# A change to a kernel

A Trainium2 kernel in raw Bass. Each change is traced through the code before it is run; then its result is given, and at the end why.

## The kernel

This version passes the check below. Parts that the changes do not touch are left out, as marked.

~~~python
from contextlib import ExitStack
import concourse.bass as bass
from concourse import mybir
ALU = mybir.AluOpType
ACT = mybir.ActivationFunctionType
F32 = mybir.dt.float32
F32R = mybir.dt.float32r
BF16 = mybir.dt.bfloat16
I32 = mybir.dt.int32
U32 = mybir.dt.uint32
AX_X = mybir.AxisListType.X
# ... lines 12 to 17 stand in the diff
    E = gate_w.shape[0]
    HD = 16
    KD = D // P
    TT = T // P
    NT = B * TT
    PAIRS = P // (2 * HD)
    KB = 64
    NKB = T // KB
    TILES = KD * NKB * PAIRS
    BLOCKS = KD * NKB
    BANKS = 4
    RING = 4
# ... lines 30 to 33 left out
    assert SCALE == 0.25 and KD == 2 and NKB == 8 and TT == 4 and E == 8 and B >= 3
    ROW = D + 4
    ID, MEAN, VAR, RSTD = D, D + 1, D + 2, D + 3
    REGION = B * T + P
    SLOTS = 8
    STEPS = -(-(NT + E) // SLOTS)
# ... lines 40 to 59 stand in the diff
    def natural(v):
        return v.rearrange("p (kb i) -> p kb i", i=KB)
    def split_order(v, j):
        if PROJ[j][0] == "k":
# ... lines 64 to 69 stand in the diff
            return es.enter_context(nc.semaphore(name))
        x_ring = sb("x_ring", [P, 4 * TT, D])
        ctx_in = sb("ctx_in", [P, TT, D])
        xhat = sb("xhat", [P, TT, D])
        ctxT = sb("ctxT", [P, KD, T])
        xhatT = sb("xhatT", [P, KD, T])
        split = sb("split", [P, 4, 2, T], F32R)
        kstack = [sb(f"kstack{h}", [P, PAIRS, 2, T], F32R) for h in range(KD)]
        qstack = [sb(f"qstack{h}", [P, PAIRS, T], F32R) for h in range(KD)]
        v_rows = sb("v_rows", [P, 2, NKB, 2 * PAIRS, 2 * HD])
        v_scaled = sb("v_scaled", [P, RING, PAIRS, 2 * HD])
        probs = sb("probs", [P, RING, PAIRS, T])
        neg_max = sb("neg_max", [P, RING, PAIRS])
        z_sum = sb("z_sum", [P, RING, PAIRS])
        z_inv = sb("z_inv", [P, RING, PAIRS])
        attnT = sb("attnT", [P, KD, T])
        wq = sb("wq", [P, KD, D])
        wk = sb("wk", [P, KD, D])
        wv = sb("wv", [P, KD, D])
        wo = sb("wo", [P, KD, D])
        bq = sb("bq", [P, KD])
        bk = sb("bk", [P, KD])
        bv_all = sb("bv_all", [P, 2, D])
        bo_all = sb("bo_all", [P, D])
        gates_in = sb("gates_in", [P, 2])
        gates = sb("gates", [P, 2])
        identity = sb("identity", [P, P])
        identity_bf = sb("identity_bf", [P, P], BF16)
        causal_bf = sb("causal_bf", [P, KB], BF16)
# ... lines 99 to 106 left out
        gate_rows = sb("gate_rows", [E, D])
        gateT = sb("gateT", [P, KD, E])
        expert_rows = split[:].rearrange("p j h t -> p (j h t)").bitcast(F32).rearrange(
            "p (e d) -> p e d", d=D)
        expertT = sb("expertT", [P, KD, E, D])
        first_wins = sb("first_wins", [P, TT, E])
        x1_rows = sb("x1_rows", [P, TT, ROW])
        x1T = sb("x1T", [P, KD, T])
# ... lines 115 to 130 left out
        upto = sb("upto", [1, E, E])
        tile_no = sb("tile_no", [1, ROUTED, E])
        past = sb("past", [1, E, NT])
# ... lines 134 to 141 stand in the diff
        row_f = sb("row_f", [1, ROUTED])
        tile_expert = sb("tile_expert", [1, ROUTED], I32)
        tile_row = sb("tile_row", [1, ROUTED], I32)
# ... lines 145 to 147 left out
        h_rows = v_flat[:, 0:SLOTS * D].rearrange("p (s d) -> p s d", d=D)
        hT = v_flat[:, SLOTS * D:(SLOTS + 4) * D].rearrange("p (s k t) -> p s k t", s=4, k=KD)
        scores_ps = es.enter_context(nc.psum_tensor("scores_ps", [P, BANKS, T], F32))
        attn_ps = es.enter_context(nc.psum_tensor("attn_ps", [P, KD, T], F32))
        misc_ps = es.enter_context(nc.psum_tensor("misc_ps", [P, 2, T], F32))
        split_dram = nc.dram_tensor("split_dram", [B, 4, 2, P, T], F32, kind="Internal").ap()
# ... lines 154 to 169 left out
        xhat_ready = sem("xhat_ready")
# ... lines 171 to 173 left out
        xhatT_filled = [sem(f"xhatT_filled{k}") for k in range(KD)]
        xhatT_copied = [sem(f"xhatT_copied{k}") for k in range(KD)]
        proj_filled = [sem(f"proj_filled_{a}{m}") for a, m in PROJ]
        proj_hi = [sem(f"proj_hi_{a}{m}") for a, m in PROJ]
        proj_lo = [sem(f"proj_lo_{a}{m}") for a, m in PROJ]
# ... lines 179 to 182 left out
        scores_done = sem("scores_done")
        half_scored = [sem(f"half_scored{h}") for h in range(KD)]
        max_done = sem("max_done")
        exp_done = sem("exp_done")
# ... lines 187 to 191 left out
        y_added = [sem(f"y_added{i}") for i in range(2)]
        expertT_filled = sem("expertT_filled")
        expertT_copied = sem("expertT_copied")
        gateT_filled = sem("gateT_filled")
        gateT_copied = sem("gateT_copied")
        gate_step = sem("gate_step")
        gate_centred = sem("gate_centred")
        x1T_filled = [sem(f"x1T_filled{k}") for k in range(KD)]
        x1T_copied = [sem(f"x1T_copied{k}") for k in range(KD)]
        x1_stats = sem("x1_stats")
# ... lines 202 to 207 stand in the diff
        onehot_ready = sem("onehot_ready")
        rank_filled = sem("rank_filled")
        rank_read = sem("rank_read")
        seen_ready = sem("seen_ready")
# ... lines 212 to 223 left out
        expert_read = [sem(f"expert_read{s}") for s in range(SLOTS)]
        row_ready = [sem(f"row_ready{s}") for s in range(SLOTS)]
        row_stored = [sem(f"row_stored{s}") for s in range(SLOTS)]
# ... lines 227 to 232 stand in the diff
        @block.sync
        def _(sp):
            def on_all(v):
# ... lines 236 to 242 left out
            def store_split(c, j):
                sp.wait_ge(proj_lo[j], c + 1)
                sp.wait_ge(proj_hi[j], c + 1)
                sp.dma_start(split_dram[bass.ds(c, 1), j].rearrange("a h p t -> (a p) h t"),
                             split[:, j].bitcast(F32)).then_inc(split_stored[PROJ[j][1]], 16)
            def load_stack(c, h):
                for a, stack in enumerate((kstack[h], qstack[h])):
                    for head in range(2):
                        for prod in range(4):
                            part = prod % 2 if a == 0 else prod // 2
                            src = split_dram[bass.ds(c, 1), 2 * a + h, part].rearrange(
# ... lines 254 to 256 left out
                            sp.dma_start(dst.bitcast(F32), src).then_inc(stack_loaded[h], 16)
# ... lines 258 to 269 left out
            for i, g in enumerate((g_xattn, g_ffn)):
# ... lines 271 to 307 left out
            for e in range(E):
                at = sp.value_load(pad_row[0:1, e:e + 1], min_val=e * REGION, max_val=e * REGION + B * T)
                sp.dma_start(regions[bass.ds(at, P), :], padding[:]).then_inc(padding_stored, 16)
# ... lines 311 to 313 left out
            def load_tile(i, s, first):
                at = sp.value_load(tile_row[0:1, bass.ds(SLOTS * i + s, 1)], min_val=0,
# ... lines 316 to 318 left out
                sp.dma_start(rows_in[:, s, :], regions[bass.ds(at, P), :]).then_inc(tile_loaded[s], 16)
# ... lines 320 to 327 left out
        def _(pool):
            nc.gpsimd.memset(identity[:], 0.0)
            nc.gpsimd.memset(identity_bf[:], 0.0)
            nc.gpsimd.memset(causal_bf[:], 0.0)
            nc.gpsimd.memset(minus_half[:], -0.5).then_inc(consts_zeroed, 1)
            pool.wait_ge(consts_zeroed, 1)
            for m in (identity, identity_bf):
                nc.gpsimd.affine_select(out=m[:], in_=m[:], compare_op=ALU.not_equal, fill=1.0, base=0,
                                        pattern=[[-1, P]], channel_multiplier=1)
            for rows, base, done in ((P, KB, consts_zeroed), (KB, 0, consts_ready)):
                last = nc.gpsimd.affine_select(out=causal_bf[0:rows], in_=causal_bf[0:rows],
                                               compare_op=ALU.is_ge, fill=NEG, base=base,
                                               pattern=[[1, KB]], channel_multiplier=-1)
# ... lines 341 to 350 left out
            nc.gpsimd.iota(tile_no[:], pattern=[[1, ROUTED], [0, E]], base=0, channel_multiplier=0,
# ... lines 352 to 355 left out
            nc.gpsimd.memset(seen[:], 0.0).then_inc(seen_ready, 1)
            nc.gpsimd.memset(ones_bf[:], 1.0).then_inc(consts_zeroed, 1)
            pool.wait_ge(consts_zeroed, 3)
            nc.gpsimd.iota(padding[:, ID:ID + 1].bitcast(U32), pattern=[[0, 1]], base=B * T,
                           channel_multiplier=1).then_inc(padding_ready, 1)
            nc.gpsimd.affine_select(out=upto[:], in_=upto[:], compare_op=ALU.is_ge, fill=0.0, base=0,
# ... lines 362 to 368 left out
                pool.wait_ge(ln_var_eps, c + 1)
                nc.gpsimd.tensor_tensor(rstd[:], var_eps[:], minus_half[:], ALU.pow).then_inc(ln_rstd, 1)
            def x_row(c, t):
                return x_ring[:, bass.ds(TT * (c % 4) + t, 1), :].rearrange("p a d -> p (a d)")
            def centre(c, ts):
                if 0 in ts:
                    pool.wait_ge(xhatT_filled[1], c)
                for t in ts:
                    last = nc.gpsimd.tensor_tensor(xhat[:, t, :], x_row(c, t),
                                                   mean_var[:, t, 0:1].to_broadcast([P, D]), ALU.subtract)
                if TT - 1 in ts:
                    last.then_inc(x_centred, 1)
            def normalise_x(c, ts):
# ... lines 382 to 384 left out
                for t in ts:
                    last = nc.gpsimd.tensor_tensor(xhat[:, t, :], xhat[:, t, :],
                                                   rstd[:, t:t + 1].to_broadcast([P, D]), ALU.mult)
                if TT - 1 in ts:
                    last.then_inc(xhat_ready, 1)
            def residual(c, ts):
                if 0 in ts:
                    pool.wait_ge(xhat_ready, c + 1)
# ... lines 393 to 408 left out
            def scale_v(b, blk):
# ... lines 410 to 412 left out
                if not (isinstance(b, int) and BLOCKS * b + blk < RING):
                    pool.wait_ge(pv_done, BLOCKS * b + blk - RING + 1)
# ... lines 415 to 417 left out
                h, kb = blk // NKB, KEY_BLOCKS[blk % NKB]
                slot = blk % RING
                rows = v_rows[:, bass.ds(b % 2, 1), kb, PAIRS * h:PAIRS * (h + 1), :]
                rows = rows.rearrange("p a g d -> p (a g) d")
                nc.gpsimd.tensor_tensor(v_scaled[:, slot], rows,
                                        z_inv[:, slot, :].unsqueeze(2).to_broadcast([P, PAIRS, 2 * HD]),
                                        ALU.mult).then_inc(v_scaled_done, 1)
            def iteration(b, first=False, ln=True):
                for blk in range(BLOCKS):
# ... lines 427 to 439 left out
                    if blk in (14, 15) and not first:
# ... lines 441 to 448 left out
            iteration(0, first=True)
# ... lines 450 to 458 left out
            def store_tile(count, s):
                pool.wait_ge(padding_ready, 1)
                pool.wait_ge(row_ready[s], count)
                nc.gpsimd.indirect_dma_start(
                    out_rows, bass.IndirectOffsetOnAxis(ap=rows_in[:, s, ID:ID + 1].bitcast(U32), axis=0),
                    rows_in[:, s, 0:D], None, bounds_check=last_id, oob_is_err=False)\
                    .then_inc(row_stored[s], 16)
            last_id = nc.gpsimd.to_reg(B * T - 1)
            with pool.Fori(1, STEPS + 1) as count:
                for s in range(SLOTS):
                    store_tile(count, s)
        @block.tensor
        def _(pe):
            def transposes(bank, source, k):
                for t in range(TT):
                    last = nc.tensor.transpose(bank[:, P * t:P * (t + 1)],
                                               source[:, t, P * k:P * (k + 1)], identity[:])
                return last
            def transpose_ctx(c, k):
                if k == 0:
                    pe.wait_ge(ctx_loaded, 16 * (c + 1))
# ... lines 480 to 493 stand in the diff
                src, w = (ctxT, wk) if a == "k" else (xhatT, wq)
# ... lines 495 to 503 stand in the diff
            def project_v(c, i, t):
                if t == 0:
                    if i == 1:
                        pe.wait_ge(v_copied[0], c + 1)
                    elif not (isinstance(c, int) and c == 0):
                        pe.wait_ge(attn_copied[0], c)
                cols = slice(P * (2 * i + t), P * (2 * i + t + 1))
                for k in range(KD):
                    last = nc.tensor.matmul(attn_ps[:, 0, D * t:D * (t + 1)], ctxT[:, k, cols],
# ... lines 513 to 528 stand in the diff
            def keys_of(h, g, kb):
                return kstack[h][:, g].rearrange("p s (i kb) -> p (s i) kb", kb=NKB)[:, :, kb]
            def transpose_x1(c, k, bank_free=None, count=0):
                for i in range(2):
                    pe.wait_ge(y_added[i], c + 1)
# ... lines 534 to 554 stand in the diff
                nc.tensor.matmul(out_all.rearrange("p (t e) -> p t e", t=TT), ones_bf[:],
                                 seen[:].unsqueeze(1).to_broadcast([P, TT, E]), start=False, stop=False)
                for t in range(TT - 1):
                    after = TT - 1 - t
                    last = nc.tensor.matmul(
                        misc_ps[:, 0, E * (t + 1):E * TT].rearrange("p (t e) -> p t e", t=after),
                        ones_bf[:], onehot[:, t:t + 1, :].to_broadcast([P, after, E]),
                        start=False, stop=(t == TT - 2))
                last.then_inc(rank_filled, 1)
            def transpose_expert(e):
# ... lines 565 to 571 stand in the diff
                blk, g = divmod(n, PAIRS)
                h, kb = blk // NKB, KEY_BLOCKS[blk % NKB]
# ... lines 574 to 588 stand in the diff
                h, kb = blk // NKB, KEY_BLOCKS[blk % NKB]
                if kb == 0:
# ... lines 591 to 597 stand in the diff
                    last = nc.tensor.matmul(attn_ps[32 * g:32 * (g + 1), h, KB * kb:T],
                                            v_scaled[:, slot, g, :], probs[:, slot, g, 0:queries(kb)],
                                            start=(kb == 0), stop=(kb == KEY_BLOCKS[-1]))
                last.then_inc(pv_done, 1)
            def prepare(c, n):
                for k in range(KD):
                    if n == AT_CTX[k]:
                        transpose_ctx(c, k)
                    if n == AT_XHAT[k]:
                        transpose_xhat(c, k)
                    for j in range(4):
                        if n == AT_PROJ[j][k]:
# ... lines 610 to 612 left out
                        if n == AT_V[i][t]:
                            project_v(c, i, t)
            def finish(c, n, prep=True):
# ... lines 616 to 639 stand in the diff
                        finish(b - 1, n, prep)
                    if prep:
                        prepare(b + 1, n)
                    elif n in AT_EXPERT:
# ... lines 644 to 657 stand in the diff
            for k in range(KD):
                last = nc.tensor.transpose(attn_ps[:, 0, E * k:E * (k + 1)],
                                           gate_rows[:, P * k:P * (k + 1)], identity[0:E, 0:E])
            last.then_inc(gateT_filled, 1)
            for n in range(TILES):
                if n == 4:
                    pe.wait_ge(weights_in, 16 * WEIGHT_DMAS)
                    pe.wait_ge(wq_scaled, 2)
                    pe.wait_ge(gateT_copied, 1)
# ... lines 667 to 669 left out
            iteration(0, first=True)
            with pe.Fori(1, B - 1) as b:
                iteration(b)
            iteration(B - 1, prep=False)
            for blk in range(-LAG, 0):
# ... lines 675 to 685 stand in the diff
            def transpose_h(i, s):
                pe.wait_ge(h_ready[s], i + 1)
                for k in range(KD):
                    last = nc.tensor.transpose(hT_banks[s % 4][:, P * k:P * (k + 1)],
                                               h_rows[:, s, P * k:P * (k + 1)], identity[:])
                last.then_inc(hT_filled[s], 1)
            def times_expert(i, s, first):
# ... lines 693 to 696 left out
                elif not first:
# ... lines 698 to 705 left out
            def step(i, first=False, last=False):
                for s in range(SLOTS):
                    if s < SLOTS - 1:
                        transpose_h(i, s + 1)
                    elif not last:
                        transpose_h(i + 1, 0)
                    times_expert(i, s, first)
            step(0, first=True)
# ... lines 714 to 717 left out
        def _(act):
            act.wait_ge(gateT_filled, 1)
            nc.scalar.copy(gateT[:].rearrange("p k e -> p (k e)"), attn_ps[:, 0, 0:KD * E])\
                .then_inc(gateT_copied, 1)
# ... lines 722 to 726 left out
            def copy(dst, src, filled, count, copied):
                act.wait_ge(filled, count)
                nc.scalar.copy(dst, src).then_inc(copied, 1)
            def split_hi(c, j):
                a, m = PROJ[j]
# ... lines 732 to 738 stand in the diff
                act.wait_ge(pv_done, BLOCKS * b + NKB * (h + 1))
                nc.scalar.copy(attnT[:, h, :], attn_ps[:, h, :]).then_inc(attn_copied[h], 1)
            def exps(b, n, first):
                blk, g = divmod(n, PAIRS)
                slot = blk % RING
                act.wait_ge(max_done, TILES * b + n + 1)
# ... lines 745 to 751 stand in the diff
                if n == AT_CTX[0]:
                    if not (isinstance(c, int) and c == 0):
                        act.wait_ge(v_filled[1], c)
                    copy(ctxT[:, 0, :], misc_ps[:, 0, :], ctxT_filled[0], c + 1, ctxT_copied[0])
                if n == AT_XHAT[0]:
                    if not (isinstance(c, int) and c == 0):
                        act.wait_ge(proj_filled[3], c)
                    copy(xhatT[:, 0, :], misc_ps[:, 0, :], xhatT_filled[0], c + 1, xhatT_copied[0])
                for j in range(4):
                    if n == AT_PROJ[j][1]:
                        split_hi(c, j)
# ... lines 763 to 772 stand in the diff
                    if not last:
                        prepare(b + 1, n)
                    elif n in AT_EXPERT:
                        copy_expert(AT_EXPERT.index(n))
                    if n == AT_ATTN[1] and not first:
# ... lines 778 to 783 stand in the diff
            for n in range(TILES):
                prepare(0, n)
            iteration(0, first=True)
            with act.Fori(1, B - 1) as b:
                iteration(b)
            iteration(B - 1, last=True)
# ... lines 790 to 795 stand in the diff
                         hT_copied[s])
        @block.vector
        def _(dve):
# ... lines 799 to 803 left out
            nc.vector.reduce_sum(gate_mean[:], gate_rows[:], AX_X).then_inc(gate_step, 1)
            dve.wait_ge(gate_step, 1)
            nc.vector.tensor_scalar(gate_mean[:], gate_mean[:], 1.0 / D, None, ALU.mult)\
# ... lines 807 to 811 left out
            nc.vector.tensor_scalar(wo[:], wo[:], gates[:, 0:1], None, ALU.mult)
            nc.vector.tensor_scalar(bo_all[:], bo_all[:], gates[:, 0:1], None, ALU.mult)\
                .then_inc(wo_scaled, 1)
            def tile_stats(c, t, row):
                nc.vector.bn_stats(stats[:, t, :], row)
            def split_lo(c, j):
# ... lines 818 to 824 stand in the diff
                if s == 0:
                    dve.wait_ge(v_filled[i], c + 1)
                for head in range(2):
                    dst = v_rows[64 * head:64 * (head + 1), bass.ds(c % 2, 1),
                                 4 * i + s:4 * i + s + 3:2, :, HD * head:HD * (head + 1)]
                    src = attn_ps[64 * s:64 * (s + 1), 0, :].rearrange(
# ... lines 831 to 833 left out
                    last = nc.vector.tensor_tensor(dst.rearrange("p a t g d -> p (a t) g d"), src,
# ... lines 835 to 837 left out
            def add_y(b, i):
                dve.wait_ge(y_filled[i], b + 1)
                if i == 0:
# ... lines 841 to 847 stand in the diff
                dve.wait_ge(route, ROUTE_STEPS * c + k)
            def finish(c, n):
                for i in range(2):
                    if n == AT_Y[i][1]:
                        add_y(c, i)
                if n in AT_X1_STATS:
                    t = AT_X1_STATS.index(n)
                    if t == 0:
                        dve.wait_ge(y_added[0], c + 1)
                        dve.wait_ge(y_added[1], c + 1)
                        nc.vector.tensor_copy(x1_rows[:, :, ID].bitcast(U32),
                                              ids[:, bass.ds(TT * c, TT)])
# ... lines 860 to 866 stand in the diff
                if n == AT_X1_VAR[0]:
                    dve.wait_ge(x1_stats, c + 1)
# ... lines 869 to 871 left out
                    last.then_inc(x1_mean_var, 1)
                if n == AT_X1_VAR[1]:
# ... lines 874 to 893 stand in the diff
                if n == AT_RANK:
                    dve.wait_ge(rank_filled, c + 1)
                    nc.vector.tensor_tensor(place[:], rank, region_base[:], ALU.add)\
                        .then_inc(rank_read, 1)
                    with nc.allow_low_precision(reason="counts up to NT, exact in bfloat16"):
                        nc.vector.reduce_sum(batch_seen[:], onehot[:].rearrange("p t e -> p e t"), AX_X)\
                            .then_inc(route, 1)
                if n == AT_RANK + 1:
                    dve.wait_ge(rank_read, c + 1)
                    nc.vector.tensor_tensor(place[:], place[:], onehot[:], ALU.mult).then_inc(route, 1)
                if n == AT_RANK + 2:
                    after(c, 5)
                    nc.vector.reduce_sum(dest_f[:], place[:], AX_X).then_inc(route, 1)
                    nc.vector.tensor_tensor(seen[:], seen[:], batch_seen[:], ALU.add)\
                        .then_inc(seen_ready, 1)
                if n == AT_RANK + 3:
                    after(c, 6)
# ... lines 911 to 921 stand in the diff
                dve.wait_ge(exp_done, TILES * b + PAIRS * (blk + 1))
                nc.vector.reciprocal(z_inv[:, blk % RING, :], z_sum[:, blk % RING, :])\
                    .then_inc(zinv_done, 1)
            def layernorm(c, n):
# ... lines 926 to 933 left out
                if n == AT_X_VAR[0]:
                    dve.wait_ge(ln_stats, c + 1)
                    if not (isinstance(c, int) and c == 0):
                        dve.wait_ge(xhat_ready, c)
# ... lines 938 to 941 left out
                if n == AT_X_VAR[1]:
# ... lines 943 to 945 left out
            def normalise_first():
                dve.wait_ge(ln_rstd, 1)
                for t in range(TT):
                    last = nc.vector.tensor_scalar(xhat[:, t, :], x_ring[:, t, :], mean_var[:, t, 0:1],
                                                   rstd[:, t:t + 1], ALU.subtract, ALU.mult)
                last.then_inc(xhat_ready, 1)
            def prepare(c, n):
                if n == AT_CTX[1]:
                    if not (isinstance(c, int) and c == 0):
                        dve.wait_ge(v_filled[1], c)
                    dve.wait_ge(ctxT_filled[1], c + 1)
                    nc.vector.tensor_copy(ctxT[:, 1, :], misc_ps[:, 1, :]).then_inc(ctxT_copied[1], 1)
                if n == AT_XHAT[1]:
                    dve.wait_ge(xhatT_filled[1], c + 1)
                    if not (isinstance(c, int) and c == 0):
                        dve.wait_ge(proj_filled[3], c)
                    nc.vector.tensor_copy(xhatT[:, 1, :], misc_ps[:, 1, :]).then_inc(xhatT_copied[1], 1)
# ... lines 963 to 969 left out
            def iteration(b, first=False, ln=True, prep=True):
                for n in range(TILES):
                    if prep:
                        prepare(b + 1, n)
                    if not first:
# ... lines 975 to 977 left out
                    if n % PAIRS == 0 and not (first and n < 2 * PAIRS):
                        invert_z(b, n // PAIRS - 2)
                    maxes(b, n, first)
            for n in range(TILES):
# ... lines 982 to 984 left out
            for n in range(TILES):
                prepare(0, n)
            for n in range(TILES):
                layernorm(1, n)
            dve.wait_ge(consts_ready, 2)
            iteration(0, first=True)
# ... lines 991 to 993 left out
            iteration(B - 1, ln=False, prep=False)
            invert_z(B, -2)
            invert_z(B, -1)
            for n in range(TILES):
                finish(B - 1, n)
            steps = [0]
            def then(instruction):
                steps[0] += 1
                instruction.then_inc(plan, 1)
                dve.wait_ge(plan, steps[0])
            def over_tiles(v):
                return v.unsqueeze(1).to_broadcast([1, ROUTED, E])
            dve.wait_ge(counts_filled, 1)
            counts = attn_ps[0:1, 0, 0:E]
            nc.vector.tensor_tensor(pad_row[:], counts, region_base[0:1, 0, :], ALU.add)\
                .then_inc(plan_ready, 1)
            then(nc.vector.tensor_tensor(past[:], counts.unsqueeze(2).to_broadcast([1, E, NT]),
                                         thresholds[:], ALU.is_gt))
            then(nc.vector.reduce_sum(tiles_of[:], past[:], AX_X))
# ... lines 1013 to 1022 stand in the diff
            then(nc.vector.scalar_tensor_tensor(row_f[:], expert_f[:], float(REGION // P), in_region[:],
                                                ALU.mult, ALU.add))
            nc.vector.tensor_scalar(tile_expert[:], expert_f[:], float(E - 1), None, ALU.min)
            nc.vector.tensor_scalar(tile_row[:], row_f[:], float(P), None, ALU.mult)\
                .then_inc(plan_ready, 1)
            def normalise(i, s):
                dve.wait_ge(tile_loaded[s], 16 * (i + 1))
                nc.vector.tensor_scalar(h_rows[:, s, :], rows_in[:, s, 0:D], rows_in[:, s, MEAN:MEAN + 1],
                                        rows_in[:, s, RSTD:RSTD + 1], ALU.subtract, ALU.mult)\
                    .then_inc(h_ready[s], 1)
            def weigh(i, s):
                dve.wait_ge(expert_filled[s], i + 1)
                nc.vector.scalar_tensor_tensor(h_rows[:, s, :], h_rows[:, s, :], gates[:, 1:2],
                                               expert_banks[s % 4], ALU.mult, ALU.add)\
                    .then_inc(expert_read[s], 1)
            def add_rows(i, s):
                dve.wait_ge(expert_read[s], i + 1)
                nc.vector.tensor_tensor(rows_in[:, s, 0:D], rows_in[:, s, 0:D], h_rows[:, s, :], ALU.add)\
                    .then_inc(row_ready[s], 1)
            def step(i, last=False):
                for s in range(SLOTS):
# ... lines 1044 to 1046 left out
                    elif not last:
# ... lines 1048 to 1057 left out
def kernel(**inputs):
# ... lines 1059 to 1064 left out
    for name in _INS:
        a = _np.ascontiguousarray(inputs[name])
        arrays[f"in_{name}"] = a
        args.append(nc.dram_tensor(f"in_{name}", a.shape, _mybir.dt.from_np(a.dtype),
                                   kind="ExternalInput").ap())
    shape = tuple(inputs["x"].shape)
    args.append(nc.dram_tensor("out_x", shape, _mybir.dt.float32, kind="ExternalOutput").ap())
# ... lines 1072 to 1074 left out
~~~

## The check

Each version is built for the chip and then run in the instruction-level simulator with its race detector on. The run must end, and the outputs must be finite and agree with the reference within bounds. A version can fail by a data race, a semaphore race, a deadlock, NaN or inf, wrong values, a read of memory that it has not written, or a refusal by the build. The simulator fills memory that was never written with NaN and refuses most reads of bytes that still belong to an earlier tile.

## Change 1, to the kernel above

~~~diff
--- before.py
+++ after.py
@@ -12,6 +12,16 @@
 P = 128
 EPS = 1e-5
 NEG = -1e30
+def bank_uses(short, pairs, banks):
+    use, at = [], 0
+    for is_short in short:
+        for g in range(pairs):
+            use.append(at)
+            at += 1 if not is_short or g % 2 else 0
+    last = {u: n for n, u in enumerate(use)}
+    before = [last[u - banks] if u >= banks else last[at + u - banks] - len(use) for u in use]
+    assert at % banks == 0
+    return [u % banks for u in use], before
 def attention_moe_kernel(nc, x, ctx, g_xattn, g_ffn, w_q, b_q, w_k, b_k, w_v, b_v, w_o, b_o,
                          gate_w, expert_w, out):
     B, T, D = x.shape
@@ -40,20 +50,24 @@
     ROUTE_STEPS = 6
     ROUTED = STEPS * SLOTS
     KEY_BLOCKS = 0, 7, 1, 6, 2, 5, 3, 4
+    SHORT = [T - KB * kb <= T // 2 for _ in range(KD) for kb in KEY_BLOCKS]
+    BANK_OF, READ_BEFORE = bank_uses(SHORT, PAIRS, BANKS)
     AT_CTX = 0, 1
-    AT_PROJ = (7, 9), (12, 15), (31, 35), (44, 47)
-    AT_XHAT = 16, 23
+    AT_PROJ = (7, 9), (12, 15), (33, 36), (43, 46)
+    AT_XHAT = 28, 24
     AT_V = (49, 52), (57, 60)
-    AT_Y = (17, 20), (25, 28)
-    AT_X1T = 33, 37
-    AT_GATE, AT_RANK = 43, 51
+    AT_Y = (17, 19), (20, 23)
+    AT_X1T = 29, 31
+    AT_GATE, AT_LOGITS, AT_RANK = 37, 43, 51
     AT_ATTN = 43, 11
-    AT_EXPERT = 20, 21, 27, 28, 31, 32, 60, 61
     AT_X_STATS = 8, 13, 15, 19
-    AT_X_VAR = 22, 24
-    AT_X1_STATS = 29, 30, 31, 32
-    AT_X1_VAR = 33, 34
+    AT_X_VAR = 22, 25
+    AT_X1_STATS = 25, 26, 27, 29
+    AT_X1_VAR = 31, 32
     LO_LATER = 2
+    AT_EXPERT = 22, 28, 33, 38, 44, 50, 55, 60
+    EXPERT_BANK = 1, 0, 0, 0, 0, 1, 1, 1
+    PROJ_BANK = 0, 1, 0, 0
     PROJ = ("k", 0), ("k", 1), ("q", 0), ("q", 1)
     def queries(kb):
         return T - KB * kb
@@ -64,6 +78,9 @@
             return v.rearrange("p (i kb) -> p kb i", kb=NKB)
         return natural(v)
     with ExitStack() as es:
+        def score_columns(n, width):
+            half = T // 2 * (n % 2) if SHORT[n // PAIRS] else 0
+            return scores_ps[:, BANK_OF[n], half:half + width]
         def sb(name, shape, dt=F32):
             return es.enter_context(nc.sbuf_tensor(name, shape, dt))
         def sem(name):
@@ -134,8 +151,10 @@
         tiles_of = sb("tiles_of", [1, E])
         tiles_upto = sb("tiles_upto", [1, E, E])
         ends = sb("ends", [1, E])
-        ended = sb("ended", [1, ROUTED, E])
-        ended_tiles = sb("ended_tiles", [1, ROUTED, E])
+        shared = sb("shared", [E, 2 * ROUTED * E])
+        logitsT = shared[:, 0:T]
+        ended = shared[0:1, 0:ROUTED * E].rearrange("p (r e) -> p r e", e=E)
+        ended_tiles = shared[0:1, ROUTED * E:].rearrange("p (r e) -> p r e", e=E)
         expert_f = sb("expert_f", [1, ROUTED])
         first_tile = sb("first_tile", [1, ROUTED])
         in_region = sb("in_region", [1, ROUTED])
@@ -202,6 +221,8 @@
         x1_mean_var = sem("x1_mean_var")
         x1_var_eps = sem("x1_var_eps")
         x1_rstd = sem("x1_rstd")
+        logitsT_filled = sem("logitsT_filled")
+        logitsT_copied = sem("logitsT_copied")
         logits_filled = sem("logits_filled")
         logits_read = sem("logits_read")
         route = sem("route")
@@ -227,6 +248,7 @@
         x_t = x.rearrange("b (t p) d -> b p t d", p=P)
         ctx_t = ctx.rearrange("b (t p) d -> b p t d", p=P)
         out_rows = out.rearrange("b t d -> (b t) d")
+        y_banks = attn_ps[:, 1], misc_ps[:, 0]
         hT_banks = [scores_ps[:, i, 0:D] for i in range(4)]
         expert_banks = [attn_ps[:, 0, 0:D], attn_ps[:, 1, 0:D], misc_ps[:, 0, 0:D], misc_ps[:, 1, 0:D]]
         block = es.enter_context(nc.Block())
@@ -480,14 +502,15 @@
                     if not (isinstance(c, int) and c < 2):
                         pe.wait_ge(seen_ready, c - 1)
                     elif c == 1:
-                        pe.wait_ge(proj_lo[2], c)
-                if k == 1 and not (isinstance(c, int) and c == 0):
-                    pe.wait_ge(proj_lo[3], c)
+                        pe.wait_ge(proj_lo[3], c)
                 transposes(misc_ps[:, k], ctx_in, k).then_inc(ctxT_filled[k], 1)
             def transpose_xhat(c, k):
                 if k == 0:
                     pe.wait_ge(xhat_ready, c + 1)
-                pe.wait_ge(proj_lo[k], c + 1)
+                if k == 1 or isinstance(c, int) and c < 2:
+                    pe.wait_ge(proj_lo[k], c + 1)
+                else:
+                    pe.wait_ge(y_added[1], c - 1)
                 transposes(misc_ps[:, k], xhat, k).then_inc(xhatT_filled[k], 1)
             def project(c, j, k):
                 a, m = PROJ[j]
@@ -495,9 +518,9 @@
                 if k == 0:
                     for i in range(KD):
                         pe.wait_ge(ctxT_copied[i] if a == "k" else xhatT_copied[i], c + 1)
-                    if j == 3 and not (isinstance(c, int) and c < 2):
-                        pe.wait_ge(x1T_copied[1], c - 1)
-                half = nc.tensor.matmul(misc_ps[:, m, :], w[:, k, P * m:P * (m + 1)], src[:, k, :],
+                    if j == 3:
+                        pe.wait_ge(proj_lo[2], c + 1)
+                half = nc.tensor.matmul(misc_ps[:, PROJ_BANK[j], :], w[:, k, P * m:P * (m + 1)], src[:, k, :],
                                         start=(k == 0), stop=(k == KD - 1))
                 if k == KD - 1:
                     half.then_inc(proj_filled[j], 1)
@@ -513,16 +536,16 @@
                                             wv[:, k, :], start=(k == 0), stop=(k == KD - 1))
                 if t == 1:
                     last.then_inc(v_filled[i], 1)
-            def project_out(c, i, t):
+            def project_out(c, i, t, bank_free=None, count=0):
                 if t == 0:
                     if i == 0:
                         for h in range(KD):
                             pe.wait_ge(attn_copied[h], c + 1)
                     else:
-                        pe.wait_ge(y_added[0], c + 1)
+                        pe.wait_ge(bank_free, count)
                 cols = slice(P * (2 * i + t), P * (2 * i + t + 1))
                 for h in range(KD):
-                    last = nc.tensor.matmul(attn_ps[:, 1, D * t:D * (t + 1)], attnT[:, h, cols],
+                    last = nc.tensor.matmul(y_banks[i][:, D * t:D * (t + 1)], attnT[:, h, cols],
                                             wo[:, h, :], start=(h == 0), stop=(h == KD - 1))
                 if t == 1:
                     last.then_inc(y_filled[i], 1)
@@ -534,21 +557,26 @@
                 if k == 1 and bank_free is not None:
                     pe.wait_ge(bank_free, count)
                 transposes((attn_ps[:, 1], misc_ps[:, 1])[k], x1_rows, k).then_inc(x1T_filled[k], 1)
-            def gate_logits(c, bank_free=None, count=0):
+            def gate(c):
+                for k in range(KD):
+                    pe.wait_ge(x1T_copied[k], c + 1)
+                for k in range(KD):
+                    last = nc.tensor.matmul(attn_ps[0:E, 1, :], gateT[:, k, :], x1T[:, k, :],
+                                            start=(k == 0), stop=(k == KD - 1))
+                last.then_inc(logitsT_filled, 1)
+            def logits(c, bank_free=None, count=0):
+                pe.wait_ge(gateT_copied, 1)
+                pe.wait_ge(logitsT_copied, c + 1)
                 if bank_free is not None:
                     pe.wait_ge(bank_free, count)
-                pe.wait_ge(x1T_copied[0], c + 1)
-                pe.wait_ge(x1T_copied[1], c + 1)
                 for t in range(TT):
-                    for k in range(KD):
-                        last = nc.tensor.matmul(misc_ps[:, 0, E * t:E * (t + 1)],
-                                                x1T[:, k, P * t:P * (t + 1)], gateT[:, k, :],
-                                                start=(k == 0), stop=(k == KD - 1))
+                    last = nc.tensor.transpose(misc_ps[:, 1, E * t:E * (t + 1)],
+                                               logitsT[:, P * t:P * (t + 1)], identity[0:E, 0:E])
                 last.then_inc(logits_filled, 1)
-            def ranks(c):
+            def ranks(c, bank_free, count):
+                pe.wait_ge(bank_free, count)
                 pe.wait_ge(onehot_ready, c + 1)
                 pe.wait_ge(seen_ready, c + 1)
-                pe.wait_ge(logits_read, c + 1)
                 out_all = misc_ps[:, 0, 0:TT * E]
                 nc.tensor.matmul(out_all, earlier_bf[:], onehot[:].rearrange("p t e -> p (t e)"),
                                  start=True, stop=False)
@@ -565,7 +593,7 @@
                 for k in range(KD):
                     for f in range(KD):
                         last = nc.tensor.transpose(
-                            misc_ps[:, e % 2, D * k + P * f:D * k + P * (f + 1)],
+                            misc_ps[:, EXPERT_BANK[e], D * k + P * f:D * k + P * (f + 1)],
                             expert_rows[:, KD * e + f, P * k:P * (k + 1)], identity[:])
                 last.then_inc(expertT_filled, 1)
             def score(b, n, first):
@@ -574,15 +602,23 @@
                 L = queries(kb)
                 if kb == 0 and g == 0:
                     pe.wait_ge(stack_loaded[h], 16 * STACK_DMAS * (b + 1))
-                if not (first and n < BANKS):
-                    pe.wait_ge(exp_done, TILES * b + n - BANKS + 1)
-                s = scores_ps[:, n % BANKS, :]
-                product = nc.tensor.matmul(s[:, 0:L], keys_of(h, g, kb),
-                                           qstack[h][:, g, KB * kb:T], start=True, stop=False)
-                if n % (NKB * PAIRS) == NKB * PAIRS - 1:
+                for m in (n, n + 1):
+                    if not (first and READ_BEFORE[m] < 0):
+                        pe.wait_ge(exp_done, TILES * b + READ_BEFORE[m] + 1)
+                    product = nc.tensor.matmul(score_columns(m, L), keys_of(h, m % PAIRS, kb),
+                                               qstack[h][:, m % PAIRS, KB * kb:T],
+                                               start=not (SHORT[blk] and m == n + 1), stop=False)
+                if m % (NKB * PAIRS) == NKB * PAIRS - 1:
                     product.then_inc(half_scored[h], 1)
-                nc.tensor.matmul(s[:, 0:KB], identity_bf[:], causal_bf[:], start=False, stop=True)\
-                    .then_inc(scores_done, 1)
+                if SHORT[blk]:
+                    both = scores_ps[:, BANK_OF[n], :].rearrange("p (a q) -> p a q", a=2)[:, :, 0:KB]
+                    nc.tensor.matmul(both, identity_bf[:],
+                                     causal_bf[:].unsqueeze(1).to_broadcast([P, 2, KB]),
+                                     start=False, stop=True).then_inc(scores_done, 2)
+                else:
+                    for m in (n, n + 1):
+                        nc.tensor.matmul(score_columns(m, KB), identity_bf[:], causal_bf[:],
+                                         start=False, stop=True).then_inc(scores_done, 1)
             def times_v(b, blk, first=False):
                 if blk < 0:
                     b, blk = b - 1, blk + BLOCKS
@@ -591,7 +627,7 @@
                     if h == 0:
                         pe.wait_ge(v_copied[1], b + 1)
                     elif not first:
-                        pe.wait_ge(x1T_copied[0], b)
+                        pe.wait_ge(logitsT_copied, b)
                 pe.wait_ge(v_scaled_done, BLOCKS * b + blk + 1)
                 slot = blk % RING
                 for g in range(PAIRS):
@@ -616,24 +652,30 @@
                 for i in range(2):
                     for t in range(2):
                         if n == AT_Y[i][t]:
-                            project_out(c, i, t)
+                            if prep:
+                                project_out(c, i, t, proj_lo[0], c + 3)
+                            else:
+                                project_out(c, i, t, seen_ready, c)
                 if n == AT_X1T[0]:
                     transpose_x1(c, 0)
                 if n == AT_X1T[1]:
                     if prep:
                         transpose_x1(c, 1, xhatT_copied[1], c + 3)
                     else:
-                        transpose_x1(c, 1, expertT_copied, 6)
+                        transpose_x1(c, 1, expertT_copied, 1)
                 if n == AT_GATE:
+                    gate(c)
+                if n == AT_LOGITS:
+                    logits(c)
+                if n == AT_RANK:
                     if prep:
-                        gate_logits(c, proj_lo[2], c + 3)
+                        ranks(c, proj_lo[3], c + 3)
                     else:
-                        gate_logits(c, expertT_copied, 5)
-                if n == AT_RANK:
-                    ranks(c)
+                        ranks(c, expertT_copied, 5)
             def iteration(b, first=False, prep=True):
                 for n in range(TILES):
-                    score(b, n, first)
+                    if n % 2 == 0:
+                        score(b, n, first)
                     if n % PAIRS == 2 and not (first and n < LAG * PAIRS):
                         times_v(b, n // PAIRS - LAG, first)
                     if not first:
@@ -644,14 +686,13 @@
                         e = AT_EXPERT.index(n)
                         if e == 0:
                             pe.wait_ge(experts_in, 32)
-                            pe.wait_ge(seen_ready, B - 1)
+                            pe.wait_ge(xhatT_copied[1], B)
                         elif e == 1:
-                            pe.wait_ge(proj_lo[3], B)
-                        elif e == 6:
-                            pe.wait_ge(rank_read, B - 1)
-                            pe.wait_ge(x1T_copied[1], B - 1)
-                        elif e > 1:
-                            pe.wait_ge(expertT_copied, e - 1)
+                            pe.wait_ge(y_added[1], B - 1)
+                        elif e == 5:
+                            pe.wait_ge(logits_read, B - 1)
+                        else:
+                            pe.wait_ge(expertT_copied, e)
                         transpose_expert(e)
             pe.wait_ge(consts_ready, 1)
             pe.wait_ge(gate_centred, 1)
@@ -675,11 +716,12 @@
                 times_v(B, blk)
             for i in range(2):
                 for t in range(2):
-                    project_out(B - 1, i, t)
+                    project_out(B - 1, i, t, seen_ready, B)
             transpose_x1(B - 1, 0)
             transpose_x1(B - 1, 1, expertT_copied, E)
-            gate_logits(B - 1)
-            ranks(B - 1)
+            gate(B - 1)
+            logits(B - 1)
+            ranks(B - 1, y_added[1], B)
             pe.wait_ge(seen_ready, B + 1)
             nc.tensor.matmul(attn_ps[:, 0, 0:E], ones_bf[:], seen[:], start=True, stop=True)\
                 .then_inc(counts_filled, 1)
@@ -732,7 +774,7 @@
                 act.wait_ge(proj_filled[j], c + 1)
                 if not (isinstance(c, int) and c == 0):
                     act.wait_ge(split_stored[m], 32 * c)
-                nc.scalar.activation(split_order(split[:, j, 0, :], j), natural(misc_ps[:, m, :]),
+                nc.scalar.activation(split_order(split[:, j, 0, :], j), natural(misc_ps[:, PROJ_BANK[j], :]),
                                      ACT.Identity,
                                      bias=(bk if a == "k" else bq)[:, m:m + 1]).then_inc(proj_hi[j], 1)
             def copy_attn(b, h):
@@ -745,7 +787,7 @@
                 if g == 0 and not (first and blk < RING):
                     act.wait_ge(pv_done, BLOCKS * b + blk - RING + 1)
                 L = queries(KEY_BLOCKS[blk % NKB])
-                nc.scalar.activation(probs[:, slot, g, 0:L], scores_ps[:, n % BANKS, 0:L], ACT.Exp,
+                nc.scalar.activation(probs[:, slot, g, 0:L], score_columns(n, L), ACT.Exp,
                                      bias=neg_max[:, slot, g:g + 1],
                                      accum_out=z_sum[:, slot, g:g + 1]).then_inc(exp_done, 1)
             def prepare(c, n):
@@ -763,10 +805,12 @@
             def copy_x1T(c, k):
                 copy(x1T[:, k, :], (attn_ps[:, 1, :], misc_ps[:, 1, :])[k], x1T_filled[k], c + 1,
                      x1T_copied[k])
+            def copy_logits(c):
+                copy(logitsT, attn_ps[0:E, 1, :], logitsT_filled, c + 1, logitsT_copied)
             def copy_expert(e):
                 act.wait_ge(expertT_filled, e + 1)
                 nc.scalar.activation(expertT[:, :, e, :],
-                                     misc_ps[:, e % 2, :].rearrange("p (k f) -> p k f", k=KD), ACT.Copy,
+                                     misc_ps[:, EXPERT_BANK[e], :].rearrange("p (k f) -> p k f", k=KD), ACT.Copy,
                                      scale=gates[:, 1:2]).then_inc(expertT_copied, 1)
             def iteration(b, first=False, last=False):
                 for n in range(TILES):
@@ -778,6 +822,8 @@
                         copy_attn(b - 1, 1)
                     if n in AT_X1T and not first:
                         copy_x1T(b - 1, AT_X1T.index(n))
+                    if n == AT_GATE and not first:
+                        copy_logits(b - 1)
                     if n == AT_ATTN[0]:
                         copy_attn(b, 0)
                     exps(b, n, first)
@@ -790,6 +836,7 @@
             copy_attn(B - 1, 1)
             for k in range(KD):
                 copy_x1T(B - 1, k)
+            copy_logits(B - 1)
             with act.Fori(0, STEPS) as i:
                 for s in range(SLOTS):
                     copy(hT[:, s % 4].rearrange("p k t -> p (k t)"), hT_banks[s % 4], hT_filled[s], i + 1,
@@ -818,7 +865,7 @@
                 a, m = PROJ[j]
                 dve.wait_ge(proj_hi[j], c + 1)
                 nc.vector.scalar_tensor_tensor(
-                    split_order(split[:, j, 1, :], j), natural(misc_ps[:, m, :]),
+                    split_order(split[:, j, 1, :], j), natural(misc_ps[:, PROJ_BANK[j], :]),
                     (bk if a == "k" else bq)[:, m:m + 1],
                     split_order(split[:, j, 0, :], j).bitcast(F32), ALU.add, ALU.subtract).then_inc(proj_lo[j], 1)
             def copy_v(c, i, s):
@@ -841,7 +888,7 @@
                     dve.wait_ge(resid_ready, b + 1)
                     dve.wait_ge(regions_stored, 16 * TT * b + 16)
                 nc.vector.tensor_tensor(x1_rows[:, 2 * i:2 * i + 2, 0:D],
-                                        attn_ps[:, 1, :].rearrange("p (t d) -> p t d", t=2),
+                                        y_banks[i].rearrange("p (t d) -> p t d", t=2),
                                         x_ring[:, bass.ds(TT * (b % 4) + 2 * i, 2), :], ALU.add)\
                     .then_inc(y_added[i], 1)
             def after(c, k):
@@ -860,7 +907,7 @@
                     last = nc.vector.bn_stats(x1_bn[:, t, :], x1_rows[:, t, 0:D])
                     if t == TT - 1:
                         last.then_inc(x1_stats, 1)
-                logits = misc_ps[:, 0, 0:TT * E].rearrange("p (t e) -> p t e", t=TT)
+                logits = misc_ps[:, 1, 0:TT * E].rearrange("p (t e) -> p t e", t=TT)
                 rank = misc_ps[:, 0, 0:TT * E].rearrange("p (t e) -> p t e", t=TT)
                 def over_experts(v):
                     return v.unsqueeze(2).to_broadcast([P, TT, E])
@@ -874,20 +921,20 @@
                     dve.wait_ge(x1_mean_var, c + 1)
                     nc.vector.tensor_scalar(x1_eps[:], x1_rows[:, :, VAR], EPS, None, ALU.add)\
                         .then_inc(x1_var_eps, 1)
-                if n == AT_GATE:
+                if n == AT_LOGITS:
                     dve.wait_ge(logits_filled, c + 1)
                     nc.vector.reduce_max(best[:], logits, AX_X).then_inc(route, 1)
-                if n == AT_GATE + 1:
+                if n == AT_LOGITS + 1:
                     after(c, 1)
                     nc.vector.tensor_tensor(ranked[:], logits, over_experts(best[:]), ALU.is_equal)\
                         .then_inc(logits_read, 1)
                     dve.wait_ge(logits_read, c + 1)
                     nc.vector.tensor_tensor(ranked[:], ranked[:], first_wins[:], ALU.mult)\
                         .then_inc(route, 1)
-                if n == AT_GATE + 2:
+                if n == AT_LOGITS + 2:
                     after(c, 2)
                     nc.vector.reduce_max(top_rank[:], ranked[:], AX_X).then_inc(route, 1)
-                if n == AT_GATE + 3:
+                if n == AT_LOGITS + 3:
                     after(c, 3)
                     nc.vector.tensor_tensor(onehot[:], ranked[:], over_experts(top_rank[:]), ALU.is_equal)\
                         .then_inc(onehot_ready, 1)
@@ -911,11 +958,16 @@
                     nc.vector.tensor_copy(dest[:], dest_f[:]).then_inc(dest_ready, 1)
             def maxes(b, n, first):
                 blk, g = divmod(n, PAIRS)
-                dve.wait_ge(scores_done, TILES * b + n + 1)
-                nc.vector.tensor_reduce(neg_max[:, blk % RING, g:g + 1],
-                                        scores_ps[:, n % BANKS, 0:queries(KEY_BLOCKS[blk % NKB])],
-                                        AX_X, ALU.max,
-                                        negate=True).then_inc(max_done, 1)
+                L = queries(KEY_BLOCKS[blk % NKB])
+                if not SHORT[blk]:
+                    dve.wait_ge(scores_done, TILES * b + n + 1)
+                    nc.vector.tensor_reduce(neg_max[:, blk % RING, g:g + 1], score_columns(n, L),
+                                            AX_X, ALU.max, negate=True).then_inc(max_done, 1)
+                elif n % 2 == 0:
+                    dve.wait_ge(scores_done, TILES * b + n + 2)
+                    both = scores_ps[:, BANK_OF[n], :].rearrange("p (a q) -> p a q", a=2)[:, :, 0:L]
+                    nc.vector.tensor_reduce(neg_max[:, blk % RING, g:g + 2], both,
+                                            AX_X, ALU.max, negate=True).then_inc(max_done, 2)
             def invert_z(b, blk):
                 if blk < 0:
                     b, blk = b - 1, blk + BLOCKS
@@ -1013,10 +1065,10 @@
             then(nc.vector.tensor_tensor(tiles_upto[:], tiles_of[:].unsqueeze(1).to_broadcast([1, E, E]),
                                          upto[:], ALU.mult))
             then(nc.vector.reduce_sum(ends[:], tiles_upto[:], AX_X))
-            then(nc.vector.tensor_tensor(ended[:], tile_no[:], over_tiles(ends[:]), ALU.is_ge))
-            nc.vector.tensor_tensor(ended_tiles[:], ended[:], over_tiles(tiles_of[:]), ALU.mult)
-            then(nc.vector.reduce_sum(expert_f[:], ended[:], AX_X))
-            then(nc.vector.reduce_sum(first_tile[:], ended_tiles[:], AX_X))
+            then(nc.vector.tensor_tensor(ended, tile_no[:], over_tiles(ends[:]), ALU.is_ge))
+            nc.vector.tensor_tensor(ended_tiles, ended, over_tiles(tiles_of[:]), ALU.mult)
+            then(nc.vector.reduce_sum(expert_f[:], ended, AX_X))
+            then(nc.vector.reduce_sum(first_tile[:], ended_tiles, AX_X))
             then(nc.vector.tensor_tensor(in_region[:], tile_no[:, :, 0], first_tile[:], ALU.subtract))
             then(nc.vector.scalar_tensor_tensor(in_region[:], expert_f[:], float(E), in_region[:],
                                                 ALU.is_lt, ALU.mult))
~~~

### Trace

1. Hunks in order.
- `bank_uses`: a static map from score tile to PSUM bank, and the tile to be read first.
- Constants: `SHORT`, `BANK_OF`, `READ_BEFORE`, new `AT_*`, `EXPERT_BANK`, `PROJ_BANK`; `AT_XHAT` becomes 28, 24.
- `score_columns`: a view of one bank of `scores_ps`, within half a bank for short tiles.
- `shared` [E, 2*ROUTED*E] holds `logitsT`, `ended`, `ended_tiles`.
- Semaphores `logitsT_filled`, `logitsT_copied`; `y_banks` = attn bank 1, misc bank 0.
- PE: waits of `transpose_ctx`, `transpose_xhat`, `project`, `project_out`; new `gate` and `logits`; `ranks`, `transpose_expert`, paired `score`, `times_v`, `finish`, tail.
- ACT: `split_hi`, `exps`, `copy_logits`, `copy_expert`.
- DVE: `split_lo`, `add_y`, logits bank, paired `maxes`, routing steps, `ended` views.

2. Bank map. PAIRS=4, TILES=64. Blocks alternate long (4 uses) and short (2 uses), so `at`=48 and the assert holds. Tiles 0-3 take uses 0-3, 4-5 use 4, 6-7 use 5, 8-11 uses 6-9. Tile 4 waits for tile 0, tile 8 for 2, tile 10 (use 8) for 5, tile 11 for 7. At the wrap, tiles 0-3 get -6, -5, -3, -1, so tile 3 waits for tile 63 of the previous trip, the last reader of use 47. The `first` skip covers only these negatives. Closed.

3. Is the second half of a short bank accumulated onto old data? The first product has `start=True`; the Trainium skill's PSUM page says this clears the whole bank's bits on the written quadrants. The second has `start=False`, different columns and clear bits, so it overwrites. The mask matmul writes [P, 2, KB] at stride 256 and adds to both halves. Width is at most 256, so 256+L stays within 512. Closed.

4. Counts. A short mask adds 2 to `scores_done`; `maxes` waits for n+2 at even n, writes `g:g+2` and adds 2 to `max_done`. `exps` needs n+1 and then n+2, both met by that jump. Long tiles add 1 each. Over 64 tiles both totals are 64. After the loop `m` is n+1, so `half_scored` lands on tiles 31 and 63. The skill does not show a compute increment of 2; it speaks of 1, which leaves a small build doubt.

5. Bank misc 0 over one trip b: ctx0@0, proj0@7-9, Y1@20-23, xhat0@28, proj2@33-36, proj3@43-46, rank@51. Y1 waits `proj_lo[0], c + 3` = b+2, right for batch b+1. xhat0 waits `y_added[1], c - 1` = b, right for batch b-1. proj2 waits `xhatT_copied`; proj3 waits `proj_lo[2], c + 1`; rank waits `proj_lo[3], c + 3`. The next ctx0 waits `seen_ready, c - 1`, which batch c-3 brings to c-1. At c=2 that count is already met by the memset, but PE earlier waited `v_copied[0]` at step 57, and DVE issues that copy after `split_lo` j=3. Closed.

6. Bank misc 1: ctx1@1, proj1@12-15, xhat1@24, x1T1@31, logits@43. The waits are `ctxT_copied`, `proj_lo[1]`, `xhatT_copied[1], c + 3`, and in `gate` `x1T_copied`. The dropped wait of ctx1: logits are read by DVE at 43-44, and score tiles late in the trip wait for exps that follow later maxes on DVE. Closed.

7. Attn bank 1. `AT_ATTN` 43, 11 with `times_v` at n%4==2 fits LAG=3: block 15 lands at step 10, block 8 at 46. Y0@17, x1T0@29, gate@37 fit between. `times_v` waits `logitsT_copied, b`, which batch b-1 raises to b at ACT step 37. Closed.

8. Last trip. misc 1: e0@22, x1T1@31 (waits `expertT_copied` 1), logits@43, e5@50 (waits `logits_read`), e6, e7 (6, 7). misc 0: Y1, e1@28 (waits `y_added[1]`), e2, e3, e4 (2, 3, 4), rank@51 (5). `project_out(c, i, t, seen_ready, c)` with c=B-2 waits B-2, while the rank of B-3 gives B-1: one short. By step 20 of this trip PE has waited for exps of this trip, whose maxes follow that rank read on DVE, so the access is ordered anyway. Tail: Y1 waits B, x1T1 waits E, ranks waits `y_added[1], B`. Closed.

9. Cycles. PE@33 needs ACT@28; gate@37 needs ACT@31; logits@43 needs ACT@37; proj3@43 needs DVE@38; rank@51 needs `onehot_ready` from DVE@46. A DVE step d needs scores up to d-1, already issued by PE in each case. add_y moves from 20 to 19; `invert_z` at 16 precedes either, so Pool has the same released blocks. No cycle found.

10. Swapped transposes. `transpose_xhat` still has `if k == 0: pe.wait_ge(xhat_ready, c + 1)`, but k=1 now runs at 24, before k=0 at 28. Does k=1 read `xhat` early? In the prelude it waits `proj_lo[1]`; DVE must normalise batch 0 before its `prepare(0, ...)`, because DVE waits there for these transposes. In trip b, `times_v`@22 waits `v_scaled_done` of block 2, which Pool raises after its previous trip's work; DVE's own `xhat_ready, c` wait at 22 fits `xhat` being finished by then. Ordered if that normalisation sits in the earlier trip, as it appears to.

11. The other side: `centre` waits only `xhatT_filled[1], c`, now met at step 24, while k=0 reads `xhat` at 28. Can Pool overwrite it? For batch 1, DVE's `layernorm(1, n)` follows all of `prepare(0, n)`, including copies after `v_filled`, so its statistics come after k=0. In a middle trip, `z_inv` of block k is made at DVE step 4k+8, after max 4k+7, hence after PE score step 4k+6. Once `scale_v` of block 6 has run, PE step 30 is past and the transposes at 28 are complete, because matmuls complete in order. Only a `centre` placed before `scale_v` of block 6 would race. The lines placing it (427 to 439) are left out. Its statistics come at DVE 22-25, so the window is about two blocks. This stays open.

12. `gate`: gateT [128,8] against x1T [128,512] gives [8,512] in one bank. Transposes take logitsT [8,128] with an 8x8 identity. ACT writes `logitsT` before PE reads it, by `logitsT_copied`. `ended` reuses partition 0 only after `counts_filled`, later than every logits transpose. `shared[:, 0:T]` needs 2*ROUTED*E ≥ 512, so ROUTED ≥ 32; B is not printed, and B up to 4 would be too small.

13. Weighing. The accounts of banks, bits and counts close. The riskiest access is Pool's rewrite of `xhat` against the k=0 transpose; the `z_inv` chain orders it if `centre` follows block 6. The batch size and the increment of 2 are lesser doubts. The forecast is a pass, with a data race on `xhat` as the leading alternative.

Verdict before the run: it passes the check (chance of passing: 60 in 100).

### Result

The version failed with a data race.

~~~text
RaceCondition: Single-core race (core 0)
WRITE(xhat) without proper synchronization with prior op READ(xhat) which is PE instruction #120, but this WRITE is only synchronized with PE instructions through #112.
Prior Instruction I-1604 :  PE Matmult wait:S[proj_lo_k0]>=2 out=[dt.float32@misc_ps_set:[[1024, 128], [1, 128]]] in=[dt.float32@identity_set:[[128, 128], [1, 128]], dt.float32@xhat_set:[[1024, 128], [1, 128]]] start_tensor_calc=True stop_tensor_calc=True is_transpose=True tile_size=(128, 128) tile_position=(0, 0) 
Current Instruction I-876 :  PL TensorTensor wait:S[xhatT_filled1]>=2 out=[dt.float32@xhat_set:[[1024, 128], [1, 256]]] in=[dt.float32@x_ring_set+2048:[[4096, 128], [1, 256]], dt.float32@mean_var_set:[[8, 128], [0, 256]]] op=AluOpType.subtract 
~~~

## Trying a fix

Step 11 found it. The WRITE is `centre` for batch 2, released by `xhatT_filled[1]` at 2; the READ, PE instruction #120, is batch 1's k=0 transpose with `proj_lo_k0` at 2. PE order is covered only through #112. Step 10's `xhat_ready` test has the same reversed slip.

~~~diff
--- before.py
+++ after.py
@@ -395,5 +395,5 @@
             def centre(c, ts):
                 if 0 in ts:
-                    pool.wait_ge(xhatT_filled[1], c)
+                    pool.wait_ge(xhatT_filled[0], c)
                 for t in ts:
                     last = nc.gpsimd.tensor_tensor(xhat[:, t, :], x_row(c, t),
@@ -506,5 +506,5 @@
                 transposes(misc_ps[:, k], ctx_in, k).then_inc(ctxT_filled[k], 1)
             def transpose_xhat(c, k):
-                if k == 0:
+                if k == 1:
                     pe.wait_ge(xhat_ready, c + 1)
                 if k == 1 or isinstance(c, int) and c < 2:
~~~

With `AT_XHAT` at 28, 24 the k=0 transposes are the last readers, so `xhatT_filled[0]` at c covers both halves, and the first reader, k=1, now takes the `xhat_ready` wait. PE reaches step 28 after `times_v` of block 3, so a deadlock needs `centre` placed before `scale_v` of block 3, which is unlikely but left out. A hidden second race is the larger risk; a pass is likely. Chance of passing: 84 in 100.

The patched version passed the check.

The run confirms that the pair of edits removes the reported race, in the simulator only, as the patched version was not run on a chip. The patch cures the fault and keeps the schedule; `centre` now waits for the k=0 transposes at PE step 28. Moving `xhat_ready` to k=1 is not proven needed alone. The forecast's deadlock case was already excluded: counted back, #112 places `centre` after the scaling of block 5.

## Why change 1 failed

The Trainium skill's TensorE page says that matmuls complete in program order, and from that and the message comes the rule: a semaphore covers only work at or before its increment. Before change 1, `AT_XHAT = 16, 23` made k=1 the last reader, so its count also covered k=0. A chip is exposed too: the architecture page says engines synchronize only through semaphores, so batch 2 data may reach batch 1's transpose.

The trace in hindsight. Step 13 rested the pass on `centre` following the scaling of block 6. Nothing printed supports that. The guard written for this overwrite had lost half its meaning, and the statistics help no further: `if n == AT_X_VAR[0]` is DVE step 22, which follows max 21 and so only PE score step 20. That should have made a race the forecast.

Step 10 leaned in part on DVE's `xhat_ready` wait at step 22 for the k=1 read at PE step 24. Score step 24 waits for the exps of tiles 18 and 19, so it needs DVE maxes only through 19; that support fails. Its other chain, `v_scaled_done` at step 22 behind Pool's earlier trip, is not shown false, but the lines that place the normalisation are left out; the patched version waits explicitly.

Step 8's `seen_ready` wait, one short, stays in the patched version, which passes in the simulator. Step 12's size doubt is likewise answered there for the tested batch count only.

To carry over. When a schedule change swaps two reads on one engine, look up every wait on the one that used to be last, and every wait issued only before the one that used to be first. Each may have covered both reads through program order alone.
